# A change to a kernel

A Trainium2 kernel in raw Bass. Each change is traced through the code before it is run; then its result is given, and at the end why.

## The inputs

From the reference program:

~~~python
kernel_name = 'mk_prb_d1_jaxref_r4_ac90a2'
_drawn_inputs = setup_inputs
def setup_inputs(seed: int=0):
    np.random.seed(seed)
    _w = jnp.asarray
    def _L0_attn_setup():
        import jax, jax.numpy as jnp
        import numpy as np
        EMBED_DIM = 256
        NUM_HEADS = 16
        HEAD_DIM = EMBED_DIM // NUM_HEADS
        B, T = (2, 512)
        key = jax.random.key(seed)
        ks = jax.random.split(key, 7)
        s = 0.02
        return {'x': jax.random.normal(ks[0], (B, T, EMBED_DIM), dtype=jnp.float32), 'Wq': jax.random.normal(ks[1], (EMBED_DIM, EMBED_DIM), dtype=jnp.float32) * s, 'bq': jax.random.normal(ks[2], (EMBED_DIM,), dtype=jnp.float32) * s, 'Wkv': jax.random.normal(ks[3], (2 * HEAD_DIM, EMBED_DIM), dtype=jnp.float32) * s, 'bkv': jax.random.normal(ks[4], (2 * HEAD_DIM,), dtype=jnp.float32) * s, 'Wo': jax.random.normal(ks[5], (EMBED_DIM, EMBED_DIM), dtype=jnp.float32) * s, 'bo': jax.random.normal(ks[6], (EMBED_DIM,), dtype=jnp.float32) * s}
    _L0_attn_in = _L0_attn_setup()
    def _L0_ffn_setup():
        import jax, jax.numpy as jnp
        import numpy as np
        from jax import lax
        TOP_K = 1
        key = jax.random.key(seed)
        ks = jax.random.split(key, 9)
        B, N, C = (4, 512, 256)
        E, L, R = (6, 100, 16)
        return {'feats': jax.random.normal(ks[0], (B, N, C), jnp.float32), 'A': jax.random.normal(ks[1], (E, L, R), jnp.float32) * 0.05, 'B': jax.random.normal(ks[2], (E, R, C), jnp.float32) * 0.05, 'w_gate': jax.random.normal(ks[3], (C, E), jnp.float32) * 0.02, 'wt_w': jax.random.normal(ks[4], (C, C), jnp.float32) * (1.0 / np.sqrt(C)), 'wt_b': jax.random.normal(ks[5], (C,), jnp.float32) * 0.01, 'wd_w': jax.random.normal(ks[6], (C, C), jnp.float32) * (1.0 / np.sqrt(C)), 'wd_b': jax.random.normal(ks[7], (C,), jnp.float32) * 0.01, 'scale': jnp.full((1,), 0.001, jnp.float32)}
    _L0_ffn_in = _L0_ffn_setup()
    _d = {'L0_attn_x': _L0_attn_in['x'], 'L0_attn_Wq': _L0_attn_in['Wq'], 'L0_attn_bq': _L0_attn_in['bq'], 'L0_attn_Wkv': _L0_attn_in['Wkv'], 'L0_attn_bkv': _L0_attn_in['bkv'], 'L0_attn_Wo': _L0_attn_in['Wo'], 'L0_attn_bo': _L0_attn_in['bo'], 'L0_ffn_A': _L0_ffn_in['A'], 'L0_ffn_B': _L0_ffn_in['B'], 'L0_ffn_w_gate': _L0_ffn_in['w_gate'], 'L0_ffn_wt_w': _L0_ffn_in['wt_w'], 'L0_ffn_wt_b': _L0_ffn_in['wt_b'], 'L0_ffn_wd_w': _L0_ffn_in['wd_w'], 'L0_ffn_wd_b': _L0_ffn_in['wd_b'], 'L0_ffn_scale': _L0_ffn_in['scale']}
    _x0 = _d['L0_attn_x']
    _d['L0_attn_x'] = jax.random.normal(jax.random.fold_in(jax.random.key(seed), 1), (16, 512, 256), dtype=_x0.dtype)
    del _x0
    return _d
def setup_inputs(seed=0):
    import zlib
    import numpy as np
    out = dict(_drawn_inputs(seed))
    spreads = {}
    factors = {'L0_attn_Wq': 8.0,
     'L0_attn_bq': 8.0,
     'L0_attn_Wkv': 8.0,
     'L0_attn_bkv': 8.0,
     'L0_attn_Wo': 8.0,
     'L0_attn_bo': 5.436,
     'L0_ffn_A': 8.0,
     'L0_ffn_B': 8.0,
     'L0_ffn_w_gate': 8.0,
     'L0_ffn_wt_w': 8.0,
     'L0_ffn_wt_b': 8.0,
     'L0_ffn_wd_w': 8.0,
     'L0_ffn_wd_b': 8.0}
    for name, (base, spread) in spreads.items():
        noise = np.random.default_rng([zlib.crc32(name.encode()), seed]).standard_normal(out[name].shape)
        drawn = base * np.exp(spread * noise) if base else spread * noise
        out[name] = jnp.asarray(drawn.astype(out[name].dtype))
    for name, factor in factors.items():
        out[name] = (out[name] * factor).astype(out[name].dtype)
    return out
~~~

## The kernel

This version passes the check below. Parts that the changes do not touch are left out, as marked.

~~~python
from contextlib import ExitStack
import concourse.bass as bass
from concourse import mybir
F32 = mybir.dt.float32
F16 = mybir.dt.float16
BF16 = mybir.dt.bfloat16
I32 = mybir.dt.int32
ALU = mybir.AluOpType
ACT = mybir.ActivationFunctionType
AX = mybir.AxisListType.X
XY = mybir.AxisListType.XY
NB = 16
T = 512
C = 256
H = 16
D = 16
NE = 6
NL = 100
NR = 16
ER = NE * NR
U0, K0, V0, WC = C, C + ER, C + ER + D, C + ER + D + 32
UKW = ER + D
LN_EPS = 1e-5
F32_EPS = 1.1920928955078125e-07
N1, N2 = 4, 3
PR = 12
LB = 44
LV = 12
NT = 64 * NB
SLOT = {
    "load": -100, "stats0": -80, "stats1": -79, "stats2": -78, "stats3": -77, "aggr": -76, "var": -75.4,
    "root": -74.4, "refine": -73.2, "norm": -70.2, "xt0": -57, "xt1": -56.9, "xte0": -56.4, "xte1": -56.3,
    "residual": -55.2, "uk": -53, "uke": -52.4, "ks": -51.2, "kd": -48.2, "q0": -49, "qe0": -48.4, "qs0": -47.2,
    "qw0": -44.2, "vg": -45, "vge": -44.4, "q1": -41, "qe1": -40.4, "qs1": -39.2, "qw1": -36.2, "qread": -18.2,
    "vt": -37, "vte": -36.4, "gate": -34.2, "mask": -31.2, "mk": -29, "mke": -28.4, "utm": -27.2, "s": -21,
    "smax": -20.4, "sexp": -18.2, "ssum": -16.2, "snorm": -15.2, "p": -9, "pte": -8.4, "a": -5, "mm": -4.4,
    "d0": -1, "dexp0": -0.4, "d1": 3, "dexp1": 3.6, "guard0": 4.8, "dlog0": 10.2, "radd0": 11.8,
    "d2": 47, "dexp2": 47.6, "d3": 51, "dexp3": 51.6, "guard1": 52.8, "dlog1": 58.2, "radd1": 59.8,
    "o0": 159, "fo0": 159.6, "st0": 161.2, "o1": 167, "fo1": 167.6, "st1": 169.2,
}
FIRST = {
    "residual": 2.2, "qread": -35, "p": 1.2, "pte": 1.8, "a": 5.2, "mm": 5.8, "d0": 9.2, "dexp0": 9.8,
    "d1": 13.2, "dexp1": 13.8, "guard0": 14.8, "dlog0": 20.2, "radd0": 21.8,
}
LAST = {
    "o0": 125, "fo0": 125.6, "st0": 127.2, "o1": 126, "fo1": 126.6, "st1": 127.6,
}
SETUP = {
    "rng": -72, "rg": -71, "two": -70.5, "bs": -70, "scl": -69.5, "alpha": -60, "bw0": -34, "bwe0": -33.4,
    "bw1": -33.8, "bwe1": -33.3, "w2": -25, "w2e": -24.4,
}
HALF = {"ms": 1.3, "mt": 3.2, "mte": 3.8, "md": 4.4}
QUARTER = {"ot": 63.3, "ow": 64.2}
PARTH = {"lr": 66.2, "or": 66.3, "rec": 68.8, "lw": 69.4, "rb": 72.2, "on": 75.2}
PE_NAMES = ("ab", "pv", "rg", "bs", "bw0", "bw1", "w2", "xt0", "xt1", "uk", "q0", "q1", "vg", "vt", "mk", "s", "p",
            "a", "d0", "d1", "d2", "d3", "mt", "o0", "o1")
ACT_NAMES = ("root", "alpha", "bwe0", "bwe1", "w2e", "xte0", "xte1", "vge", "vte", "mke", "sexp", "pte", "dexp0",
             "dexp1", "dexp2", "dexp3", "dlog0", "dlog1", "mte", "ex", "ot")
DVE_NAMES = ("rng", "two", "scl", "stats0", "stats1", "stats2", "stats3", "aggr", "var", "refine", "uke", "qe0",
             "qe1", "gate", "smax", "ssum", "mm", "mx", "rec", "fo0", "fo1")
POOL_NAMES = ("refine", "norm", "residual", "ks", "qs0", "qs1", "mask", "utm", "snorm", "guard0", "guard1", "radd0",
              "radd1", "ms", "on")
SP_NAMES = ("load", "kd", "qw0", "qw1", "qread", "md", "ow", "lr", "or", "lw", "rb", "st0", "st1")
def slots():
    at = {}
    def put(name, slot, key):
        at.setdefault(name, {})[round(100 * slot)] = key
    for b in range(NB):
# ... lines 69 to 91 left out
    def __init__(self, e):
        self.e, self.seen = e, {}
    def wait_ge(self, sem, value):
        if value > self.seen.get(id(sem), 0):
            self.seen[id(sem)] = value
            self.e.wait_ge(sem, value)
def build(nc, x, wcat, wqT, woT, wtT, wtb, bq, bkv, bo, wdb, As, Am, scale, out):
    ctx = ExitStack()
    with ctx:
        def sb(name, shape, dt=F32):
            return ctx.enter_context(nc.sbuf_tensor(name, shape, dt))
        def ps(name):
            return ctx.enter_context(nc.psum_tensor(name, [128, 512], F32))
        sems = {}
        def S(name):
            if name not in sems:
                sems[name] = ctx.enter_context(nc.semaphore("s_" + name))
            return sems[name]
        X = sb("X", [128, 2, 4, C])
        XN = sb("XN", [128, 2, 4, C])
        Rs = sb("Rs", [128, 5, 4, C])
# ... lines 113 to 122 left out
        xT = sb("xT", [128, 2, 2, T])
        qf = sb("qf", [128, 2, T])
        Qp = sb("Qp", [128, 2, 2, T], F16)
        Q16 = sb("Q16", [128, 2, H, T // 2], F16)
        UK = sb("UK", [128, T])
        KS = sb("KS", [128, 2, T], F16)
        K16 = sb("K16", [128, 3, T], F16)
        VGs = sb("VGs", [128, 128])
        VK = sb("VK", [128, 3, 4, 32])
        G = sb("G", [128, 4, NE])
        UTm = sb("UTm", [128, T])
        mk = sb("mk", [128, 4, ER], BF16)
# ... lines 135 to 146 left out
        PT = sb("PT", [128, T])
# ... lines 148 to 150 left out
        P = sb("P", [128, PR, T])
        M = sb("M", [128, 2, 2, H])
        Ms = sb("Ms", [128, 2, H])
        M2 = sb("M2", [128, 2, 2, H], F16)
        MT = sb("MT", [64, 2, 128], F16)
# ... lines 156 to 158 left out
        Rb = sb("Rb", [128, T])
        Op = sb("Op", [128, T])
        On = sb("On", [128, 2, 2, T])
        OUT = sb("OUT", [128, 2, 2, C])
        wc = sb("wc", [128, 2, WC])
        wq = sb("wq", [128, 2, C])
        wo = sb("wo", [128, 2, C])
        wt = sb("wt", [128, 2, C])
        BW = sb("BW", [128, 2, ER + 1])
# ... lines 168 to 170 left out
        bq_s = sb("bq_s", [128, 2])
        bk_s = sb("bk_s", [128, D])
        ukb = sb("ukb", [128, 1])
# ... lines 174 to 182 left out
        rng = sb("rng", [128, 2])
        two = sb("two", [1, 2])
        fac = sb("fac", [1, 4])
        one = sb("one", [1, 128])
        scl = sb("scl", [128, 4])
# ... lines 188 to 190 left out
        qd = nc.dram_tensor("q_pieces", (2, 2, H, D, T), F16, kind="Internal").ap()
        od = nc.dram_tensor("o_parts", (2, 2, 8, 2, D, T), F32, kind="Internal").ap()
        ld = nc.dram_tensor("l_parts", (4, 8 * T), F32, kind="Internal").ap()
        def bc(ap, n):
            return ap.unsqueeze(len(ap.shape)).to_broadcast(list(ap.shape) + [n])
        at = slots()
        def due(name, n):
            return at[name].get(n)
        def ticks(*names):
            return sorted({n for name in names for n in at[name]})
        FREED1 = {
            "ab": lambda t: (S("mx"), t + 1), "uk": lambda b: (S("uke"), b + 1), "s": lambda b: (S("sd"), b + 1),
            "q0": lambda b: (S("qe"), 2 * b + 1), "q1": lambda b: (S("qe"), 2 * b + 2),
            "a": lambda b: (S("mm"), b + 1), "rg": lambda b: (S("two"), 1), "bs": lambda b: (S("scl"), 1),
            "o0": lambda b: (S("fo"), 2 * b + 1), "o1": lambda b: (S("fo"), 2 * b + 2),
            "d0": lambda b: (S("cx"), 4 * b + 1), "d1": lambda b: (S("cx"), 4 * b + 2),
            "d2": lambda b: (S("cx"), 4 * b + 3), "d3": lambda b: (S("cx"), 4 * b + 4),
        }
# ... lines 209 to 214 left out
        }
        def turns(freed, first, last):
            return sorted((n, name, key) for name in freed for n, key in at[name].items()
                          if name != "ab" or first <= key < last)
        TURNS = (turns(FREED1, 0, NT), turns(FREED2, LB, NT + LB))
        TURN = tuple({(name, key): k for k, (_, name, key) in enumerate(t)} for t in TURNS)
        def bank1(name, key):
            return R1[TURN[0][name, key] % N1]
        def bank2(name, key):
            return R2[TURN[1][name, key] % N2]
        def before1(name, key):
            k = TURN[0][name, key] - N1
            return FREED1[TURNS[0][k][1]](TURNS[0][k][2]) if k >= 0 else (S("id"), 0)
        def before2(name, key):
            k = TURN[1][name, key] - N2
            return FREED2[TURNS[1][k][1]](TURNS[1][k][2]) if k >= 0 else (S("id"), 0)
        def halves(ap):
            return ap.rearrange("p (i c) -> p i c", i=2)
        block = ctx.enter_context(nc.Block())
        @block.tensor
        def _(e):
            w = Engine(e)
            for n in ticks(*PE_NAMES):
                if (t := due("ab", n)) is not None:
                    u = t - LB
                    if t < NT:
                        b = t // 64
                        if t == 0:
                            w.wait_ge(S("qf"), 96)
                        if t == 16 or t and t % 64 == 0:
                            w.wait_ge(S(f"qr_{b % 2}"), 96 * (b // 2 + 1))
                        if t % 64 == 0:
                            w.wait_ge(S("kd"), 96 * (b + 1))
                        w.wait_ge(*before1("ab", t))
                    if u >= 0:
# ... lines 250 to 295 left out
                if due("w2", n) is not None:
# ... lines 297 to 299 left out
                    for c in range(2):
                        mm = e.matmul(bank2("w2", 0)[0:ER + 1, 0:C], BW[:, c, :], wc[:, c, 0:C],
                                      start=(c == 0), stop=(c == 1))
                    mm.then_inc(S("w2"))
                for c in range(2):
                    if (b := due(f"xt{c}", n)) is not None:
# ... lines 306 to 309 left out
                            mm = e.transpose(bank2(f"xt{c}", b)[:, 128 * i:128 * i + 128],
                                             XN[:, b % 2, i, 128 * c:128 * c + 128], idf[:, :])
                        mm.then_inc(S("xt"))
                if (b := due("uk", n)) is not None:
                    w.wait_ge(*before1("uk", b))
                    w.wait_ge(S("xte"), 2 * b + 2)
                    w.wait_ge(S("wcs"), 1)
                    for c in range(2):
                        mm = e.matmul(bank1("uk", b)[0:UKW, :], wc[:, c, U0:U0 + UKW], xT[:, b % 2, c, :],
                                      start=(c == 0), stop=(c == 1))
                    mm.then_inc(S("uk"))
                for g in range(2):
                    if (b := due(f"q{g}", n)) is not None:
                        w.wait_ge(*before1(f"q{g}", b))
                        w.wait_ge(S("xte"), 2 * b + 2)
                        w.wait_ge(S("wqs"), 1)
                        for c in range(2):
                            mm = e.matmul(bank1(f"q{g}", b)[:, :], wq[:, c, 128 * g:128 * g + 128], xT[:, b % 2, c, :],
                                          start=(c == 0), stop=(c == 1))
                        mm.then_inc(S("q"))
                if (b := due("vg", n)) is not None:
                    w.wait_ge(*before2("vg", b))
                    w.wait_ge(S("xte"), 2 * b + 2)
                    for c in range(2):
                        for i in range(4):
                            mm = e.matmul(bank2("vg", b)[32 * i:32 * i + 32, 0:128], wc[:, c, V0:V0 + 32],
                                          xT[:, b % 2, c, 128 * i:128 * i + 128], start=(c == 0), stop=(c == 1))
                    mm.then_inc(S("vg"))
                if (b := due("vt", n)) is not None:
                    w.wait_ge(*before2("vt", b))
                    w.wait_ge(S("vge"), b + 1)
                    e.transpose(bank2("vt", b)[:, 0:128], VGs[:, :], idf[:, :]).then_inc(S("vt"))
                if (b := due("mk", n)) is not None:
                    w.wait_ge(*before2("mk", b))
                    w.wait_ge(S("mk"), b + 1)
                    o = bank2("mk", b)[:, :].bitcast(BF16)
                    for i in range(4):
# ... lines 347 to 368 left out
                for t in range(4):
                    if (b := due(f"d{t}", n)) is not None:
                        dst = bank1(f"d{t}", b)[:, 0:C]
                        w.wait_ge(*before1(f"d{t}", b))
                        w.wait_ge(S("xte"), 2 * b + 2)
                        w.wait_ge(S("mm"), b + 1)
                        w.wait_ge(S("w2e"), 1)
# ... lines 376 to 381 left out
                if (g := due("mt", n)) is not None:
                    w.wait_ge(*before2("mt", g))
                    w.wait_ge(S("m2"), g + 1)
                    e.transpose(bank2("mt", g)[:, :].bitcast(F16)[0:64, 0:128],
                                M2[:, :, :, :].rearrange("p a k h -> p (a k h)"), idh[:, :]).then_inc(S("mt"))
                for k in range(2):
                    if (b := due(f"o{k}", n)) is not None:
                        dst = bank1(f"o{k}", b)
                        w.wait_ge(*before1(f"o{k}", b))
                        w.wait_ge(S("on"), 2 * b + 2)
                        w.wait_ge(S("wo"), 64)
                        for i in range(2):
                            t = 2 * k + i
                            for part in range(2):
                                mm = e.matmul(dst[:, C * i:C * i + C], On[:, b % 2, part, 128 * t:128 * t + 128],
                                              wo[:, part, :], start=(part == 0), stop=(part == 1))
                        mm.then_inc(S("o"))
        @block.scalar
        def _(e):
            w = Engine(e)
            e.preload_act_table_set("natural_log_exp_and_others")
            alpha = e.alloc_register("alpha")
            for n in ticks(*ACT_NAMES):
# ... lines 405 to 410 left out
                if due("alpha", n) is not None:
                    w.wait_ge(S("scl"), 1)
                    e.reg_load(alpha, scl[0:1, 2:3].bitcast(I32))
                for h in range(2):
# ... lines 415 to 478 left out
        def _(e):
# ... lines 480 to 494 left out
            for n in ticks(*DVE_NAMES):
# ... lines 496 to 512 left out
                    e.tensor_reduce(two[:, :], bank1("rg", 0)[0:1, 0:256].rearrange("p (k n) -> p k n", k=2), AX,
                                    ALU.max).then_inc(S("t0"))
# ... lines 515 to 524 left out
                    e.tensor_scalar(fac[:, 0:2], fac[:, 0:2], 2.0 ** 11, None, ALU.mult).then_inc(S("two"))
                if due("scl", n) is not None:
                    w.wait_ge(S("bs"), 1)
                    e.tensor_copy(scl[:, 0:3], bank1("bs", 0)[:, 0:3]).then_inc(S("scl"))
# ... lines 529 to 547 left out
                if (b := due("var", n)) is not None:
                    w.wait_ge(S("mvd"), b + 1)
                    w.wait_ge(S("ry"), b)
                    e.tensor_scalar(ve[:, :], mv[:, :, 1], LN_EPS, None, ALU.add).then_inc(S("ve"))
                if (b := due("refine", n)) == 0:
                    w.wait_ge(S("y0"), 1)
# ... lines 554 to 556 left out
                    w.wait_ge(S("y3"), 1)
                    e.tensor_scalar(y4[:, :], y3[:, :], -0.5, 1.5, ALU.mult, ALU.add).then_inc(S("y4"))
                    w.wait_ge(S("y4"), 1)
                    e.tensor_tensor(rstd[:, :], y4[:, :], y0[:, :], ALU.mult).then_inc(S("ry"))
                if (b := due("uke", n)) is not None:
                    w.wait_ge(S("uk"), b + 1)
                    w.wait_ge(S("bks"), 1)
                    w.wait_ge(S("utm"), b)
                    w.wait_ge(S("kl"), b)
                    e.tensor_scalar(UK[0:UKW, :], bank1("uk", b)[0:UKW, :], ukb[0:UKW, 0:1], None,
                                    ALU.add).then_inc(S("uke"))
                for g in range(2):
                    if (b := due(f"qe{g}", n)) is not None:
                        w.wait_ge(S("q"), 2 * b + g + 1)
                        w.wait_ge(S("bqs"), 1)
                        w.wait_ge(S("ql"), 2 * (b - 1) + g + 1)
                        e.tensor_scalar(qf[:, g, :], bank1(f"q{g}", b)[:, :], bq_s[:, g:g + 1], None,
                                        ALU.add).then_inc(S("qe"))
                if (b := due("gate", n)) is not None:
                    w.wait_ge(S("gt"), b + 1)
                    e.tensor_reduce(gmx[:, :], G[:, :, :], AX, ALU.max).then_inc(S("g0"))
# ... lines 578 to 585 left out
                    w.wait_ge(S("g3"), b + 1)
                    w.wait_ge(S("mk"), b)
                    e.tensor_tensor(oh[:, :, :], gw[:, :, :], bc(gm2[:, :], NE), ALU.is_equal).then_inc(S("oh"))
                if (b := due("smax", n)) is not None:
# ... lines 590 to 594 left out
                    e.tensor_tensor(Sd[:, :, :], s4, bc(smx[:, :], NL), ALU.subtract).then_inc(S("sd"))
# ... lines 596 to 601 left out
                if (b := due("mm", n)) is not None:
                    w.wait_ge(S("ma"), b + 1)
                    w.wait_ge(S("mke"), b + 1)
                    w.wait_ge(S("ones"), 5)
                    w.wait_ge(S("d"), 4 * b)
                    e.tensor_tensor(MmT[0:ER + 1, :], bank1("a", b)[0:ER + 1, :], mkT[0:ER + 1, :],
                                    ALU.mult).then_inc(S("mm"))
                if (t := due("mx", n)) is not None:
                    w.wait_ge(S("a"), t + 1)
                    w.wait_ge(S("m2"), t // 32 - 1)
                    e.tensor_reduce(M[:, t // 32 % 2, t % 2, t % 32 // 2:t % 32 // 2 + 1], bank1("ab", t)[:, :], AX,
                                    ALU.max, negate=True).then_inc(S("mx"))
                if (nh := due("rec", n)) is not None:
                    w.wait_ge(S("lr"), 16 * (nh + 1))
                    w.wait_ge(S("lw"), 16 * nh)
                    e.reciprocal(Rc[:, :], Lc[:, :]).then_inc(S("rec"))
                for k in range(2):
                    if (b := due(f"fo{k}", n)) is not None:
                        w.wait_ge(S("o"), 2 * b + k + 1)
                        w.wait_ge(S("r2"), 2 * b + k + 1)
                        w.wait_ge(S(f"st_{k}"), 16 * b)
                        e.tensor_tensor(OUT[:, k, :, :], halves(bank1(f"o{k}", b)[:, :]),
                                        Rs[:, b % 5, 2 * k:2 * k + 2, :], ALU.add).then_inc(S("fo"))
        @block.gpsimd
        def _(e):
            w = Engine(e)
# ... lines 628 to 634 left out
            for n in ticks(*POOL_NAMES):
                if (b := due("refine", n)):
# ... lines 637 to 640 left out
                    w.wait_ge(S("y3"), b + 1)
                    e.tensor_scalar(y4[:, :], y3[:, :], -0.5, 1.5, ALU.mult, ALU.add).then_inc(S("y4"))
                    w.wait_ge(S("y4"), b + 1)
                    e.tensor_tensor(rstd[:, :], y4[:, :], y0[:, :], ALU.mult).then_inc(S("ry"))
                if (b := due("norm", n)) is not None:
# ... lines 646 to 651 left out
                    for i in range(4):
                        e.tensor_scalar(XN[:, b % 2, i, :], X[:, b % 2, i, :], nmu[:, i:i + 1], rstd[:, i:i + 1],
                                        ALU.add, ALU.mult).then_inc(S("xn"))
                if (b := due("residual", n)) is not None:
                    w.wait_ge(S("xn"), 4 * b + 4)
                    w.wait_ge(S("fo"), 2 * (b - 4))
                    e.tensor_tensor(Rs[:, b % 5, :, :], X[:, b % 2, :, :], XN[:, b % 2, :, :],
                                    ALU.add).then_inc(S("r0"))
                    w.wait_ge(S("r0"), b + 1)
                    w.wait_ge(S("bo"), 16)
                    e.tensor_tensor(Rs[:, b % 5, :, :], Rs[:, b % 5, :, :],
                                    bo_s[:, :].unsqueeze(1).to_broadcast([128, 4, C]), ALU.add).then_inc(S("r1"))
                if (b := due("ks", n)) is not None:
                    w.wait_ge(S("uke"), b + 1)
                    w.wait_ge(S("kd"), 96 * b)
                    e.tensor_copy(KS[0:UKW, 0, :], UK[0:UKW, :]).then_inc(S("kh"))
                    w.wait_ge(S("kh"), b + 1)
                    e.tensor_tensor(KS[0:UKW, 1, :], UK[0:UKW, :], KS[0:UKW, 0, :], ALU.subtract).then_inc(S("kl"))
                for g in range(2):
                    if (b := due(f"qs{g}", n)) is not None:
                        w.wait_ge(S("qe"), 2 * b + g + 1)
                        w.wait_ge(S(f"qw_{g}"), 16 * b)
                        e.tensor_copy(Qp[:, g, 0, :], qf[:, g, :]).then_inc(S("qh"))
                        w.wait_ge(S("qh"), 2 * b + g + 1)
                        e.tensor_tensor(Qp[:, g, 1, :], qf[:, g, :], Qp[:, g, 0, :], ALU.subtract).then_inc(S("ql"))
                if (b := due("mask", n)) is not None:
                    w.wait_ge(S("oh"), b + 1)
                    w.wait_ge(S("mkt"), b)
                    e.tensor_copy(mk[:, :, :].rearrange("p i (e r) -> p i e r", r=NR),
                                  bc(oh[:, :, :], NR)).then_inc(S("mk"))
                if (b := due("utm", n)) is not None:
                    w.wait_ge(S("mke"), b + 1)
                    w.wait_ge(S("uke"), b + 1)
                    w.wait_ge(S("sc"), b)
                    e.tensor_tensor(UTm[0:ER, :], UK[0:ER, :], mkT[0:ER, :], ALU.mult).then_inc(S("utm"))
                if (g := due("ms", n)) is not None:
                    w.wait_ge(S("mx"), 32 * g + 32)
                    w.wait_ge(S("mt"), g)
                    e.tensor_scalar(Ms[:, :, :], M[:, g % 2, :, :], 2.0 ** -15, None, ALU.mult).then_inc(S("ms"))
                    w.wait_ge(S("ms"), g + 1)
                    e.tensor_copy(M2[:, :, 0, :], Ms[:, :, :]).then_inc(S("m1"))
                    w.wait_ge(S("m1"), g + 1)
                    e.tensor_tensor(M2[:, :, 1, :], Ms[:, :, :], M2[:, :, 0, :], ALU.subtract).then_inc(S("m2"))
                if (b := due("snorm", n)) is not None:
                    w.wait_ge(S("sr"), b + 1)
                    w.wait_ge(S("pt"), b)
                    e.tensor_tensor(En[:, :, :], Es[:, :, :], bc(sR[:, :], NL), ALU.mult).then_inc(S("en"))
                for k in range(2):
                    if (b := due(f"guard{k}", n)) is not None:
# ... lines 701 to 703 left out
                        w.wait_ge(S("c0"), 2 * b + k + 1)
                        e.tensor_tensor(cx, cx, cz, ALU.add).then_inc(S("c1"))
                    if (b := due(f"radd{k}", n)) is not None:
                        w.wait_ge(S("lg"), 2 * b + k + 1)
                        w.wait_ge(S("r1"), b + 1)
                        e.tensor_tensor(Rs[:, b % 5, 2 * k:2 * k + 2, :], Rs[:, b % 5, 2 * k:2 * k + 2, :],
                                        Cz[:, 2 * k:2 * k + 2, :], ALU.add).then_inc(S("r2"))
                if (nh := due("on", n)) is not None:
                    w.wait_ge(S("or"), 16 * (nh + 1))
                    w.wait_ge(S("rb"), 16 * (nh + 1))
                    w.wait_ge(S("o"), 2 * (nh // 2 - 1))
                    e.tensor_tensor(On[:, nh // 2 % 2, nh % 2, :].rearrange("p (t h) -> p h t", h=H),
                                    Op[:, :].rearrange("p (h t) -> p h t", h=H),
                                    Rb[:, :].rearrange("p (h t) -> p h t", h=H), ALU.mult).then_inc(S("on"))
        @block.sync
        def _(e):
            w = Engine(e)
            e.dma_start(X[:, 0, :, :], x[0].rearrange("(i p) c -> p i c", p=128)).then_inc(S("x_0"), 16)
            e.dma_start(wq[:, :, :], wqT.rearrange("(c p) n -> p c n", p=128)).then_inc(S("wq"), 16)
            e.dma_start(wc[:, :, :], wcat.rearrange("(c p) n -> p c n", p=128)).then_inc(S("wc"), 16)
            e.dma_start(bq_s[:, :], bq.rearrange("(c p) -> p c", p=128),
                        allow_slow_non_contiguous=True).then_inc(S("bq"), 16)
# ... lines 726 to 744 left out
            for n in ticks(*SP_NAMES):
# ... lines 746 to 750 left out
                if (b := due("kd", n)) is not None:
                    w.wait_ge(S("kl"), b + 1)
                    w.wait_ge(S("kc"), 2)
                    w.wait_ge(S("b"), 64 * (b - 2))
                    for k, piece in enumerate((0, 0, 1)):
                        for a in range(2):
                            p = 64 * a + 16 * k
                            e.dma_start(K16[p:p + 16, b % 3, :], KS[96:112, piece, :]).then_inc(S("kd"), 16)
                for g in range(2):
                    if (b := due(f"qw{g}", n)) is not None:
                        w.wait_ge(S("ql"), 2 * b + g + 1)
                        w.wait_ge(S(f"qr_{b % 2}"), 96 * (b // 2))
                        e.dma_start(qd[b % 2, :, 8 * g:8 * g + 8].rearrange("p h d t -> (h d) p t"),
                                    Qp[:, g, :, :]).then_inc(S(f"qw_{g}"), 16)
                if (b := due("qread", n)) is not None:
                    if b >= 2:
                        w.wait_ge(S("b"), 64 * (b - 1))
                    for h0, h1, sem in ((0, 8, "qf"), (8, H, "qr_0")) if b == 0 else ((0, H, f"qr_{b % 2}"),):
# ... lines 769 to 797 left out
                if (nh := due("or", n)) is not None:
                    w.wait_ge(S("on"), nh)
                    e.dma_start(Op[:, :], od[nh // 2 % 2, nh % 2, :, 0]).then_inc(S("or"), 16)
                if (nh := due("lw", n)) is not None:
                    w.wait_ge(S("rec"), nh + 1)
                    w.wait_ge(S("rb"), 16 * (nh - 3))
                    e.dma_start(ld[nh % 4].rearrange("(p n) -> p n", n=32), Rc[:, :]).then_inc(S("lw"), 16)
                if (nh := due("rb", n)) is not None:
                    w.wait_ge(S("lw"), 16 * (nh + 1))
                    w.wait_ge(S("on"), nh)
                    e.dma_start(Rb[:, :], ld[nh % 4].rearrange("(j t) -> j t", t=T).unsqueeze(1)
                                .to_broadcast([8, D, T])).then_inc(S("rb"), 16)
                for k in range(2):
                    if (b := due(f"st{k}", n)) is not None:
                        w.wait_ge(S("fo"), 2 * b + k + 1)
                        e.dma_start(out[b, 256 * k:256 * k + 256, :].rearrange("(i p) c -> p i c", p=128),
                                    OUT[:, k, :, :]).then_inc(S(f"st_{k}"), 16)
            for k in range(2):
                w.wait_ge(S(f"st_{k}"), 16 * NB)
                w.wait_ge(S(f"qr_{k}"), 96 * (NB // 2))
                w.wait_ge(S(f"ow_{k}"), 16 * 2 * NB)
def kernel(**inputs):
# ... lines 820 to 842 left out
    for name, v in arrays.items():
        v = np.ascontiguousarray(v)
        feed[f"in_{name}"] = v
        args.append(nc.dram_tensor(f"in_{name}", v.shape, mybir.dt.from_np(v.dtype), kind="ExternalInput").ap())
    o = nc.dram_tensor("out_0", (NB, T, C), F32, kind="ExternalOutput").ap()
# ... lines 848 to 851 left out
~~~

## The check

Each version is built for the chip and then run in the instruction-level simulator with its race detector on. The run must end, and the outputs must be finite and agree with the reference within bounds. A version can fail by a data race, a semaphore race, a deadlock, NaN or inf, wrong values, a read of memory that it has not written, or a refusal by the build. The simulator fills memory that was never written with NaN and refuses most reads of bytes that still belong to an earlier tile.

## Change 1, to the kernel above

~~~diff
--- before.py
+++ after.py
@@ -28,36 +28,41 @@
 LV = 12
 NT = 64 * NB
 SLOT = {
-    "load": -100, "stats0": -80, "stats1": -79, "stats2": -78, "stats3": -77, "aggr": -76, "var": -75.4,
-    "root": -74.4, "refine": -73.2, "norm": -70.2, "xt0": -57, "xt1": -56.9, "xte0": -56.4, "xte1": -56.3,
-    "residual": -55.2, "uk": -53, "uke": -52.4, "ks": -51.2, "kd": -48.2, "q0": -49, "qe0": -48.4, "qs0": -47.2,
-    "qw0": -44.2, "vg": -45, "vge": -44.4, "q1": -41, "qe1": -40.4, "qs1": -39.2, "qw1": -36.2, "qread": -18.2,
-    "vt": -37, "vte": -36.4, "gate": -34.2, "mask": -31.2, "mk": -29, "mke": -28.4, "utm": -27.2, "s": -21,
-    "smax": -20.4, "sexp": -18.2, "ssum": -16.2, "snorm": -15.2, "p": -9, "pte": -8.4, "a": -5, "mm": -4.4,
-    "d0": -1, "dexp0": -0.4, "d1": 3, "dexp1": 3.6, "guard0": 4.8, "dlog0": 10.2, "radd0": 11.8,
-    "d2": 47, "dexp2": 47.6, "d3": 51, "dexp3": 51.6, "guard1": 52.8, "dlog1": 58.2, "radd1": 59.8,
-    "o0": 159, "fo0": 159.6, "st0": 161.2, "o1": 167, "fo1": 167.6, "st1": 169.2,
+    "load": -116, "stats0": -97, "stats1": -96, "stats2": -95, "stats3": -94, "aggr": -93, "var": -92.4,
+    "root": -91.4, "refine": -90.2, "norm": -87.2, "xt0": -73.1, "xte0": -72.4, "xt1": -69.1, "xte1": -68.4,
+    "residual": -67.2, "q00": -57, "qe00": -56.4, "q01": -53, "qe01": -52.4, "qs0": -51.2, "qw0": -48.2,
+    "uk0": -49, "uke0": -48.4, "vg": -48.9, "vge": -48.3, "uk1": -45, "uke1": -44.4, "ks": -43.2, "kd": -40.2,
+    "q10": -41, "qe10": -40.4, "vt": -40.9, "vte": -40.3, "q11": -37, "qe11": -36.4, "qs1": -35.2, "qw1": -32.2,
+    "qread": -18.2, "gate": -38.2, "mask": -34.2, "mk": -28.9, "mke": -28.3, "utm": -27.2, "s": -21,
+    "smax": -20.4, "sexp": -18.8, "ssum": -17.4, "snorm": -16.2, "p": -12.9, "pte": -12.3, "a": -5, "mm": -4.4,
+    "d0": -1, "dexp0": -0.4, "d1": 7, "dexp1": 7.6, "guard0": 8.8, "dlog0": 13.2, "radd0": 14.8,
+    "d2": 39, "dexp2": 39.6, "d3": 47, "dexp3": 47.6, "guard1": 48.8, "dlog1": 53.2, "radd1": 54.8,
+    "o0": 131, "fo0": 131.6, "o1": 163, "fo1": 163.6, "st0": 165.2, "o2": 179, "fo2": 179.6, "o3": 183,
+    "fo3": 183.6, "st1": 185.2,
 }
 FIRST = {
-    "residual": 2.2, "qread": -35, "p": 1.2, "pte": 1.8, "a": 5.2, "mm": 5.8, "d0": 9.2, "dexp0": 9.8,
+    "residual": 2.2, "q10": -52, "qe10": -51.4, "q11": -51, "qe11": -50.4, "qs1": -49.2, "qw1": -46.2,
+    "qread": -38, "p": 1.2, "pte": 1.8, "a": 5.2, "mm": 5.8, "d0": 9.2, "dexp0": 9.8,
     "d1": 13.2, "dexp1": 13.8, "guard0": 14.8, "dlog0": 20.2, "radd0": 21.8,
 }
 LAST = {
-    "o0": 125, "fo0": 125.6, "st0": 127.2, "o1": 126, "fo1": 126.6, "st1": 127.6,
+    "o0": 125, "fo0": 125.6, "o1": 126, "fo1": 126.6, "st0": 127, "o2": 127.2, "fo2": 127.8, "o3": 128.2,
+    "fo3": 128.8, "st1": 129,
 }
 SETUP = {
-    "rng": -72, "rg": -71, "two": -70.5, "bs": -70, "scl": -69.5, "alpha": -60, "bw0": -34, "bwe0": -33.4,
+    "rng": -88, "rg": -87, "two": -86.5, "bs": -86, "scl": -85.5, "alpha": -60, "bw0": -34, "bwe0": -33.4,
     "bw1": -33.8, "bwe1": -33.3, "w2": -25, "w2e": -24.4,
 }
 HALF = {"ms": 1.3, "mt": 3.2, "mte": 3.8, "md": 4.4}
 QUARTER = {"ot": 63.3, "ow": 64.2}
 PARTH = {"lr": 66.2, "or": 66.3, "rec": 68.8, "lw": 69.4, "rb": 72.2, "on": 75.2}
-PE_NAMES = ("ab", "pv", "rg", "bs", "bw0", "bw1", "w2", "xt0", "xt1", "uk", "q0", "q1", "vg", "vt", "mk", "s", "p",
-            "a", "d0", "d1", "d2", "d3", "mt", "o0", "o1")
+PE_NAMES = ("ab", "pv", "rg", "bs", "bw0", "bw1", "w2", "xt0", "xt1", "uk0", "uk1", "q00", "q01", "q10",
+            "q11", "vg", "vt", "mk", "s", "p", "a", "d0", "d1", "d2", "d3", "mt", "o0", "o1", "o2", "o3")
 ACT_NAMES = ("root", "alpha", "bwe0", "bwe1", "w2e", "xte0", "xte1", "vge", "vte", "mke", "sexp", "pte", "dexp0",
              "dexp1", "dexp2", "dexp3", "dlog0", "dlog1", "mte", "ex", "ot")
-DVE_NAMES = ("rng", "two", "scl", "stats0", "stats1", "stats2", "stats3", "aggr", "var", "refine", "uke", "qe0",
-             "qe1", "gate", "smax", "ssum", "mm", "mx", "rec", "fo0", "fo1")
+DVE_NAMES = ("rng", "two", "scl", "stats0", "stats1", "stats2", "stats3", "aggr", "var", "refine", "uke0",
+             "uke1", "qe00", "qe01", "qe10", "qe11", "gate", "smax", "ssum", "mm", "mx", "rec", "fo0", "fo1", "fo2",
+             "fo3")
 POOL_NAMES = ("refine", "norm", "residual", "ks", "qs0", "qs1", "mask", "utm", "snorm", "guard0", "guard1", "radd0",
               "radd1", "ms", "on")
 SP_NAMES = ("load", "kd", "qw0", "qw1", "qread", "md", "ow", "lr", "or", "lw", "rb", "st0", "st1")
@@ -159,7 +164,7 @@
         Rb = sb("Rb", [128, T])
         Op = sb("Op", [128, T])
         On = sb("On", [128, 2, 2, T])
-        OUT = sb("OUT", [128, 2, 2, C])
+        OUT = sb("OUT", [128, 4, C])
         wc = sb("wc", [128, 2, WC])
         wq = sb("wq", [128, 2, C])
         wo = sb("wo", [128, 2, C])
@@ -199,10 +204,13 @@
         def ticks(*names):
             return sorted({n for name in names for n in at[name]})
         FREED1 = {
-            "ab": lambda t: (S("mx"), t + 1), "uk": lambda b: (S("uke"), b + 1), "s": lambda b: (S("sd"), b + 1),
-            "q0": lambda b: (S("qe"), 2 * b + 1), "q1": lambda b: (S("qe"), 2 * b + 2),
+            "ab": lambda t: (S("mx"), t + 1), "s": lambda b: (S("sd"), b + 1),
+            "uk0": lambda b: (S("uke"), 2 * b + 1), "uk1": lambda b: (S("uke"), 2 * b + 2),
+            "q00": lambda b: (S("qe0"), 2 * b + 1), "q01": lambda b: (S("qe0"), 2 * b + 2),
+            "q10": lambda b: (S("qe1"), 2 * b + 1), "q11": lambda b: (S("qe1"), 2 * b + 2),
             "a": lambda b: (S("mm"), b + 1), "rg": lambda b: (S("two"), 1), "bs": lambda b: (S("scl"), 1),
-            "o0": lambda b: (S("fo"), 2 * b + 1), "o1": lambda b: (S("fo"), 2 * b + 2),
+            "o0": lambda b: (S("fo"), 4 * b + 1), "o1": lambda b: (S("fo"), 4 * b + 2),
+            "o2": lambda b: (S("fo"), 4 * b + 3), "o3": lambda b: (S("fo"), 4 * b + 4),
             "d0": lambda b: (S("cx"), 4 * b + 1), "d1": lambda b: (S("cx"), 4 * b + 2),
             "d2": lambda b: (S("cx"), 4 * b + 3), "d3": lambda b: (S("cx"), 4 * b + 4),
         }
@@ -228,8 +236,6 @@
         def before2(name, key):
             k = TURN[1][name, key] - N2
             return FREED2[TURNS[1][k][1]](TURNS[1][k][2]) if k >= 0 else (S("id"), 0)
-        def halves(ap):
-            return ap.rearrange("p (i c) -> p i c", i=2)
         block = ctx.enter_context(nc.Block())
         @block.tensor
         def _(e):
@@ -310,23 +316,24 @@
                             mm = e.transpose(bank2(f"xt{c}", b)[:, 128 * i:128 * i + 128],
                                              XN[:, b % 2, i, 128 * c:128 * c + 128], idf[:, :])
                         mm.then_inc(S("xt"))
-                if (b := due("uk", n)) is not None:
-                    w.wait_ge(*before1("uk", b))
-                    w.wait_ge(S("xte"), 2 * b + 2)
-                    w.wait_ge(S("wcs"), 1)
-                    for c in range(2):
-                        mm = e.matmul(bank1("uk", b)[0:UKW, :], wc[:, c, U0:U0 + UKW], xT[:, b % 2, c, :],
-                                      start=(c == 0), stop=(c == 1))
-                    mm.then_inc(S("uk"))
-                for g in range(2):
-                    if (b := due(f"q{g}", n)) is not None:
-                        w.wait_ge(*before1(f"q{g}", b))
+                for k in range(2):
+                    if (b := due(f"uk{k}", n)) is not None:
+                        w.wait_ge(*before1(f"uk{k}", b))
+                        w.wait_ge(S("xte"), 2 * b + 2)
+                        w.wait_ge(S("wcs"), 1)
+                        for c in range(2):
+                            mm = e.matmul(bank1(f"uk{k}", b)[0:UKW, 0:C], wc[:, c, U0:U0 + UKW],
+                                          xT[:, b % 2, c, C * k:C * k + C], start=(c == 0), stop=(c == 1))
+                        mm.then_inc(S("uk"))
+                for g, k in ((0, 0), (0, 1), (1, 0), (1, 1)):
+                    if (b := due(f"q{g}{k}", n)) is not None:
+                        w.wait_ge(*before1(f"q{g}{k}", b))
                         w.wait_ge(S("xte"), 2 * b + 2)
                         w.wait_ge(S("wqs"), 1)
                         for c in range(2):
-                            mm = e.matmul(bank1(f"q{g}", b)[:, :], wq[:, c, 128 * g:128 * g + 128], xT[:, b % 2, c, :],
-                                          start=(c == 0), stop=(c == 1))
-                        mm.then_inc(S("q"))
+                            mm = e.matmul(bank1(f"q{g}{k}", b)[:, 0:C], wq[:, c, 128 * g:128 * g + 128],
+                                          xT[:, b % 2, c, C * k:C * k + C], start=(c == 0), stop=(c == 1))
+                        mm.then_inc(S(f"q{g}"))
                 if (b := due("vg", n)) is not None:
                     w.wait_ge(*before2("vg", b))
                     w.wait_ge(S("xte"), 2 * b + 2)
@@ -384,17 +391,14 @@
                     w.wait_ge(S("m2"), g + 1)
                     e.transpose(bank2("mt", g)[:, :].bitcast(F16)[0:64, 0:128],
                                 M2[:, :, :, :].rearrange("p a k h -> p (a k h)"), idh[:, :]).then_inc(S("mt"))
-                for k in range(2):
-                    if (b := due(f"o{k}", n)) is not None:
-                        dst = bank1(f"o{k}", b)
-                        w.wait_ge(*before1(f"o{k}", b))
+                for t in range(4):
+                    if (b := due(f"o{t}", n)) is not None:
+                        w.wait_ge(*before1(f"o{t}", b))
                         w.wait_ge(S("on"), 2 * b + 2)
                         w.wait_ge(S("wo"), 64)
-                        for i in range(2):
-                            t = 2 * k + i
-                            for part in range(2):
-                                mm = e.matmul(dst[:, C * i:C * i + C], On[:, b % 2, part, 128 * t:128 * t + 128],
-                                              wo[:, part, :], start=(part == 0), stop=(part == 1))
+                        for part in range(2):
+                            mm = e.matmul(bank1(f"o{t}", b)[:, 0:C], On[:, b % 2, part, 128 * t:128 * t + 128],
+                                          wo[:, part, :], start=(part == 0), stop=(part == 1))
                         mm.then_inc(S("o"))
         @block.scalar
         def _(e):
@@ -558,20 +562,21 @@
                     e.tensor_scalar(y4[:, :], y3[:, :], -0.5, 1.5, ALU.mult, ALU.add).then_inc(S("y4"))
                     w.wait_ge(S("y4"), 1)
                     e.tensor_tensor(rstd[:, :], y4[:, :], y0[:, :], ALU.mult).then_inc(S("ry"))
-                if (b := due("uke", n)) is not None:
-                    w.wait_ge(S("uk"), b + 1)
-                    w.wait_ge(S("bks"), 1)
-                    w.wait_ge(S("utm"), b)
-                    w.wait_ge(S("kl"), b)
-                    e.tensor_scalar(UK[0:UKW, :], bank1("uk", b)[0:UKW, :], ukb[0:UKW, 0:1], None,
-                                    ALU.add).then_inc(S("uke"))
-                for g in range(2):
-                    if (b := due(f"qe{g}", n)) is not None:
-                        w.wait_ge(S("q"), 2 * b + g + 1)
+                for k in range(2):
+                    if (b := due(f"uke{k}", n)) is not None:
+                        w.wait_ge(S("uk"), 2 * b + k + 1)
+                        w.wait_ge(S("bks"), 1)
+                        w.wait_ge(S("utm"), b)
+                        w.wait_ge(S("kl"), b)
+                        e.tensor_scalar(UK[0:UKW, C * k:C * k + C], bank1(f"uk{k}", b)[0:UKW, 0:C], ukb[0:UKW, 0:1],
+                                        None, ALU.add).then_inc(S("uke"))
+                for g, k in ((0, 0), (0, 1), (1, 0), (1, 1)):
+                    if (b := due(f"qe{g}{k}", n)) is not None:
+                        w.wait_ge(S(f"q{g}"), 2 * b + k + 1)
                         w.wait_ge(S("bqs"), 1)
-                        w.wait_ge(S("ql"), 2 * (b - 1) + g + 1)
-                        e.tensor_scalar(qf[:, g, :], bank1(f"q{g}", b)[:, :], bq_s[:, g:g + 1], None,
-                                        ALU.add).then_inc(S("qe"))
+                        w.wait_ge(S(f"ql{g}"), b)
+                        e.tensor_scalar(qf[:, g, C * k:C * k + C], bank1(f"q{g}{k}", b)[:, 0:C], bq_s[:, g:g + 1],
+                                        None, ALU.add).then_inc(S(f"qe{g}"))
                 if (b := due("gate", n)) is not None:
                     w.wait_ge(S("gt"), b + 1)
                     e.tensor_reduce(gmx[:, :], G[:, :, :], AX, ALU.max).then_inc(S("g0"))
@@ -615,13 +620,13 @@
                     w.wait_ge(S("lr"), 16 * (nh + 1))
                     w.wait_ge(S("lw"), 16 * nh)
                     e.reciprocal(Rc[:, :], Lc[:, :]).then_inc(S("rec"))
-                for k in range(2):
-                    if (b := due(f"fo{k}", n)) is not None:
-                        w.wait_ge(S("o"), 2 * b + k + 1)
-                        w.wait_ge(S("r2"), 2 * b + k + 1)
-                        w.wait_ge(S(f"st_{k}"), 16 * b)
-                        e.tensor_tensor(OUT[:, k, :, :], halves(bank1(f"o{k}", b)[:, :]),
-                                        Rs[:, b % 5, 2 * k:2 * k + 2, :], ALU.add).then_inc(S("fo"))
+                for t in range(4):
+                    if (b := due(f"fo{t}", n)) is not None:
+                        w.wait_ge(S("o"), 4 * b + t + 1)
+                        w.wait_ge(S("r2"), 2 * b + t // 2 + 1)
+                        w.wait_ge(S(f"st_{t // 2}"), 16 * b)
+                        e.tensor_tensor(OUT[:, t, :], bank1(f"o{t}", b)[:, 0:C], Rs[:, b % 5, t, :],
+                                        ALU.add).then_inc(S("fo"))
         @block.gpsimd
         def _(e):
             w = Engine(e)
@@ -654,7 +659,7 @@
                                         ALU.add, ALU.mult).then_inc(S("xn"))
                 if (b := due("residual", n)) is not None:
                     w.wait_ge(S("xn"), 4 * b + 4)
-                    w.wait_ge(S("fo"), 2 * (b - 4))
+                    w.wait_ge(S("fo"), 4 * (b - 4))
                     e.tensor_tensor(Rs[:, b % 5, :, :], X[:, b % 2, :, :], XN[:, b % 2, :, :],
                                     ALU.add).then_inc(S("r0"))
                     w.wait_ge(S("r0"), b + 1)
@@ -662,18 +667,19 @@
                     e.tensor_tensor(Rs[:, b % 5, :, :], Rs[:, b % 5, :, :],
                                     bo_s[:, :].unsqueeze(1).to_broadcast([128, 4, C]), ALU.add).then_inc(S("r1"))
                 if (b := due("ks", n)) is not None:
-                    w.wait_ge(S("uke"), b + 1)
+                    w.wait_ge(S("uke"), 2 * b + 2)
                     w.wait_ge(S("kd"), 96 * b)
                     e.tensor_copy(KS[0:UKW, 0, :], UK[0:UKW, :]).then_inc(S("kh"))
                     w.wait_ge(S("kh"), b + 1)
                     e.tensor_tensor(KS[0:UKW, 1, :], UK[0:UKW, :], KS[0:UKW, 0, :], ALU.subtract).then_inc(S("kl"))
                 for g in range(2):
                     if (b := due(f"qs{g}", n)) is not None:
-                        w.wait_ge(S("qe"), 2 * b + g + 1)
+                        w.wait_ge(S(f"qe{g}"), 2 * b + 2)
                         w.wait_ge(S(f"qw_{g}"), 16 * b)
-                        e.tensor_copy(Qp[:, g, 0, :], qf[:, g, :]).then_inc(S("qh"))
-                        w.wait_ge(S("qh"), 2 * b + g + 1)
-                        e.tensor_tensor(Qp[:, g, 1, :], qf[:, g, :], Qp[:, g, 0, :], ALU.subtract).then_inc(S("ql"))
+                        e.tensor_copy(Qp[:, g, 0, :], qf[:, g, :]).then_inc(S(f"qh{g}"))
+                        w.wait_ge(S(f"qh{g}"), b + 1)
+                        e.tensor_tensor(Qp[:, g, 1, :], qf[:, g, :], Qp[:, g, 0, :],
+                                        ALU.subtract).then_inc(S(f"ql{g}"))
                 if (b := due("mask", n)) is not None:
                     w.wait_ge(S("oh"), b + 1)
                     w.wait_ge(S("mkt"), b)
@@ -681,7 +687,7 @@
                                   bc(oh[:, :, :], NR)).then_inc(S("mk"))
                 if (b := due("utm", n)) is not None:
                     w.wait_ge(S("mke"), b + 1)
-                    w.wait_ge(S("uke"), b + 1)
+                    w.wait_ge(S("uke"), 2 * b + 2)
                     w.wait_ge(S("sc"), b)
                     e.tensor_tensor(UTm[0:ER, :], UK[0:ER, :], mkT[0:ER, :], ALU.mult).then_inc(S("utm"))
                 if (g := due("ms", n)) is not None:
@@ -711,7 +717,7 @@
                 if (nh := due("on", n)) is not None:
                     w.wait_ge(S("or"), 16 * (nh + 1))
                     w.wait_ge(S("rb"), 16 * (nh + 1))
-                    w.wait_ge(S("o"), 2 * (nh // 2 - 1))
+                    w.wait_ge(S("o"), 4 * (nh // 2 - 1))
                     e.tensor_tensor(On[:, nh // 2 % 2, nh % 2, :].rearrange("p (t h) -> p h t", h=H),
                                     Op[:, :].rearrange("p (h t) -> p h t", h=H),
                                     Rb[:, :].rearrange("p (h t) -> p h t", h=H), ALU.mult).then_inc(S("on"))
@@ -758,7 +764,7 @@
                             e.dma_start(K16[p:p + 16, b % 3, :], KS[96:112, piece, :]).then_inc(S("kd"), 16)
                 for g in range(2):
                     if (b := due(f"qw{g}", n)) is not None:
-                        w.wait_ge(S("ql"), 2 * b + g + 1)
+                        w.wait_ge(S(f"ql{g}"), b + 1)
                         w.wait_ge(S(f"qr_{b % 2}"), 96 * (b // 2))
                         e.dma_start(qd[b % 2, :, 8 * g:8 * g + 8].rearrange("p h d t -> (h d) p t"),
                                     Qp[:, g, :, :]).then_inc(S(f"qw_{g}"), 16)
@@ -809,9 +815,9 @@
                                 .to_broadcast([8, D, T])).then_inc(S("rb"), 16)
                 for k in range(2):
                     if (b := due(f"st{k}", n)) is not None:
-                        w.wait_ge(S("fo"), 2 * b + k + 1)
+                        w.wait_ge(S("fo"), 4 * b + 2 * k + 2)
                         e.dma_start(out[b, 256 * k:256 * k + 256, :].rearrange("(i p) c -> p i c", p=128),
-                                    OUT[:, k, :, :]).then_inc(S(f"st_{k}"), 16)
+                                    OUT[:, 2 * k:2 * k + 2, :]).then_inc(S(f"st_{k}"), 16)
             for k in range(2):
                 w.wait_ge(S(f"st_{k}"), 16 * NB)
                 w.wait_ge(S(f"qr_{k}"), 96 * (NB // 2))
~~~

### Trace

1. Hunks in diff order.
   - The tables move most stages earlier. "uk" becomes uk0/uk1, q0/q1 become q00..q11, and o0/o1 become o0..o3. FIRST gains q10/q11 and their followers but keeps `"residual": 2.2`. LAST and SETUP shift, and the name tuples follow.
   - OUT becomes [128, 4, C], the same bytes.
   - FREED1 gets new keys on uke, qe0, qe1 and fo. `halves` goes.
   - PE: uk, q and o run per 256 columns. Semaphores q0/q1 replace q; uk and o count higher.
   - DVE: uke, qe and fo run per half or quarter.
   - Pool: thresholds on uke, qe{g}, fo and o change. qh and ql split by g.
   - SP: qw waits on ql{g}, and st waits on the new fo count.

2. Split uk. `bank1(f"uk{k}", b)[0:UKW, 0:C]` receives `xT[:, b % 2, c, C * k:C * k + C]`. UKW = 96+16 = 112 and C = 256, so k=0,1 cover columns 0..511. The uk semaphore reaches 2b+k+1 and `uke{k}` waits for exactly that. `ks` and `utm` now wait for uke 2b+2: 2 for b=0, 16 for b=7, 32 for b=15. Each half is a closed two-matmul group in its own turn's bank, with `start=(c == 0)` first. Overwriting UK early is prevented by `S("utm"), b` and `S("kl"), b`. The counts are right.

3. Split q. Per g the PE increments q{g} twice a block; qe{g}{k} waits for 2b+k+1, qs{g} for 2b+2, and qw for ql{g} at b+1. The old shared counter relied on alternating g. In block 0 the new order is q00 -57, q10 -52 (FIRST), with q01 at -53 and q11 at -51. Does that order break a count? The counters are separate per g, and k=0 precedes k=1 in each. qf is protected from overwrite by `S(f"ql{g}"), b`, which means the previous block's second Pool pass has read it. Those names are written before they are read.

4. Split o. OUT[:, t, :] is filled by fo{t}, which waits for o 4b+t+1 and r2 2b+t//2+1. st{k} waits for fo 4b+2k+2 (2 and 4 for b=0; 62 and 64 for b=15) and stores OUT slots 2k and 2k+1, in the same row order as before. Overwriting is blocked by `S(f"st_{t // 2}"), 16 * b`. `on` waits for o 4(nh//2-1), and the residual for fo 4(b-4), both scaled by two correctly. The VectorE add has one PSUM and one SBUF input, within the one-PSUM-input limit that the Trainium skill's "PSUM — Partial Sum Buffer" page gives. Removing `halves` leaves no printed user of it.

5. Ring-1 turn order. Block stride is 64 ticks, as `b = t // 64` and NT = 64*NB show. Residues mod 64: q00 7, q01 11, uk0 15, uk1 19, q10 23, q11 27, s 43, a 59, d0 63, d1 7, d2 39, d3 47, o0 3, o1 35, o2 51, o3 55. So, except for block 0, whose d1 FIRST puts at 13.2, d1 of block b and q00 of block b+1 fall on one tick. `turns` sorts "d1" before "q00", while the PE code issues q00 first. Could that jam the ring? At tick 7 of such a block, with ab 7 at turn k-1, d1 has turn k and q00 turn k+1. q00 waits for turn k-3 (ab 5, `mx` 6) and d1 for k-4 (ab 4, `mx` 5). Both producers were issued before tick 7. Neither waits on the other and their banks differ, so the inversion costs nothing.

6. Last block: o3 of b=14 is at 896+183 = 1079 and o0 of b=15 at 960+125 = 1085; st1 of b=14 is 1081.2 and st0 of b=15 is 1087. The order of b, and so the fo and o counting, is kept.

7. Block order at the start, for stages with a FIRST override. The engines walk `ticks(...)` in ascending order, so a stage whose waits count b needs block 0's tick below block 1's. The body of slots is only partly printed; the overrides read as belonging to block 0, and `64 * b + slot` fits the ab numbering.
   - p: 1.2 against 64-12.9 = 51.1, in order.
   - a: 5.2 against 59, in order.
   - d1: 13.2 against 71, in order.
   - guard0: 14.8 against 72.8, in order.
   - qread: -38 against 45.8, in order.
   - residual: 2.2 against 64-67.2 = -3.2. Block 1 comes first. Formerly it was 64-55.2 = 8.8, after 2.2.

8. Does the residual code tolerate block 1 before block 0? On Pool at tick -3.2, b=1: `w.wait_ge(S("xn"), 8)` is met by norm of block 1 at 64-87.2 = -23.2, itself after norm of block 0 at -87.2. The fo wait has value -12, and `Engine.wait_ge` drops it. The first add increments r0 from 0 to 1. Then comes `w.wait_ge(S("r0"), b + 1)`, a wait for r0 ≥ 2.

9. Can anything else raise r0 to 2? The only printed increment is `.then_inc(S("r0"))` in this same Pool branch, once a block. Block 0's is at tick 2.2, later in the same Pool instruction stream, behind the wait. The wrapper emits the wait because 2 exceeds its `seen` value of 0. Pool therefore stops there. The stream is in order, so block 0's residual never issues; the Pool ops after it (ms at 1.3 and onward per half, guard0, radd0) never run either. PE then lacks `m2` for mt, and SP never gets the stores' `fo`. The final `w.wait_ge(S(f"st_{k}"), 16 * NB)` cannot be met.

10. Is an earlier failure likely? Before tick -3.2 the chain is load, stats, norm, xt, q, uk, ks, kd and gate. kd at -40.2 and qread at -38 follow qw1 at -46.2 on SP, and mk -28.9 follows mask -34.2. The printed semaphores there agree. The unprinted load and xte waits cannot be examined; moving d3 to 47 still leaves block b-2's last xT read at 64b-81, before xte0 at 64b-72.4.

11. Weighing: the split matmuls, counters and stores are consistent, and the d1/q00 tie is harmless. The moved residual slot puts block 1 ahead of the overridden block 0, and its r0 threshold then depends on an instruction queued behind it. This holds on every schedule, unless the unprinted part of slots places blocks differently. The forecast is a deadlock, with Pool held at r0 ≥ 2.

Verdict before the run: it deadlocks (chance of passing: 6 in 100).

### Result

The version deadlocked.

~~~text
DeadlockException: Deadlock detected!
simulate(): machine quiescent with 45 timeline(s) still parked — deadlock:
  core 0 I-10115: parked on SemWait { wait: SyncWait { sync_type: semaphore, id: 122, ant_name: Some("s_gt"), wait_mode: sem_ge_imm, wait_value: Some(2), wait_reg: None }, receive_overhead_ns: 7 }
  core 0 I-13267: parked on SemWait { wait: SyncWait { sync_type: semaphore, id: 214, ant_name: Some("s_r0"), wait_mode: sem_ge_imm, wait_value: Some(2), wait_reg: None }, receive_overhead_ns: 8 }
  core 0 I-14533: parked on SemWait { wait: SyncWait { sync_type: semaphore, id: 197, ant_name: Some("s_ql0"), wait_mode: sem_ge_imm, wait_value: Some(2), wait_reg: None }, receive_overhead_ns: 0 }
  core 0 I-240: parked on SemWait { wait: SyncWait { sync_type: semaphore, id: 141, ant_name: Some("s_mx"), wait_mode: sem_ge_imm, wait_value: Some(27), wait_reg: None }, receive_overhead_ns: 29 }
[cut]
~~~

## Trying a fix

Steps 7 to 9 found this: `s_r0` parked at 2 is the second wait of block 1's residual, at -3.2, ahead of block 0's at 2.2. A repair can put block 0 first; moving its FIRST tick below -3.2 keeps the new SLOT table.

~~~diff
--- before.py
+++ after.py
@@ -42,5 +42,5 @@
 }
 FIRST = {
-    "residual": 2.2, "q10": -52, "qe10": -51.4, "q11": -51, "qe11": -50.4, "qs1": -49.2, "qw1": -46.2,
+    "residual": -5.2, "q10": -52, "qe10": -51.4, "q11": -51, "qe11": -50.4, "qs1": -49.2, "qw1": -46.2,
     "qread": -38, "p": 1.2, "pte": 1.8, "a": 5.2, "mm": 5.8, "d0": 9.2, "dexp0": 9.8,
     "d1": 13.2, "dexp1": 13.8, "guard0": 14.8, "dlog0": 20.2, "radd0": 21.8,
~~~

At -5.2 block 0's residual follows its norm (-87.2) and precedes block 1's, so `r0` and `r1` count up in block order and Pool goes on to `qs0` and `guard0`. No other printed Pool stage falls between -5.2 and -3.2, and no count or buffer changes. The parked waits on `ql0` 2, `gt` 2 and `mx` 27 likely follow from the halt. The remaining risk is a second fault in left-out waits or later blocks, which the early halt hid. Chance of passing: 88 in 100.

The patched version passed the check.

The pass confirms that block 0's residual before block 1's is enough; the split stages stand with it, and the version was not run on a chip. The patch cures the order. It gives up the delay of block 0's residual past tick 0. That the other parked waits were followers fits the pass. Placing block 1 at -3.2 guessed at the left-out slots body. No other printed FIRST entry needs mending.

## Why change 1 failed

The rule comes from the code: a count that means "block b done" needs the blocks in order on the one engine that raises it. Before the change that order held, because block 1's residual stood at 64 - 55.2 = 8.8, after block 0's override at 2.2. A chip would hang too: the Trainium skill's "Debugging Trainium Hangs" page lists unsatisfiable semaphore waits as a cause.

The trace in hindsight. The forecast was right, and by the real cause: steps 7 to 9 found the order and the self-wait. The slip is in step 9, in "ms at 1.3 and onward per half": ms waits for `S("mx"), 32 * g + 32`, at least 32, so it cannot run at tick 1.3; 1.3 reads as an offset to a tick that the left-out part of `slots` sets. Step 9's "PE then lacks `m2` for mt" holds, but the run stopped before that point: a wait for mx ≥ 27 is still parked, short of the 32 that ms needs. Step 7 rested on the partly unprinted slots body, and the results agree with its reading. The patched version passes with the split uk, q and o stages and the d1/q00 tie of steps 2 to 6 unchanged.

To carry over. When a schedule table shifts a stage and the first block has its own override, compute block 1's tick against the override. If the stage waits, in one engine's stream, for a count of its own counter that only the earlier block's increment can complete, an inversion deadlocks it. Without such a wait, a consumer that waits for the count can take block 1's increment for block 0's.
